# Four-layer graph network over 4096 nodes, sparse gathers or dense attention

A Trainium2 kernel in raw Bass, and a series of changes to it. Each change is traced through the code, then its result is given.

The kernel first scans the adjacency matrix in 32 tiles of 128 rows: SP loads, DVE forms keys and takes the top 24 neighbours per row with `max` and `match_replace`, and ACT sums squares as a check. DVE then computes a place for each row by degree, Pool scatters the rows into `sorted_rows`, and SP loads them back into `rows`. In the sparse path, for each of four layers, SP loads slot indices, Pool gathers neighbour rows from `tables[layer]`, and DVE, ACT and PE update `xs` (the last layer's sum goes to `h_s` alone), after which Pool scatters the new rows into the next table or `out`. Buffers alternate by tile parity `b`. Counting semaphores order the engines, and `Chain` counts DVE's own steps on `dve_step`.

## The inputs

The reference program's inputs, by name, type and shape:

~~~text
x: float32 [4096, 128]
adj: int32 [4096, 4096]
L1_gnn_Wq: float32 [128, 128]
L1_gnn_Wk: float32 [128, 128]
L1_gnn_Wv: float32 [128, 128]
L1_gnn_W1: float32 [128, 128]
L1_gnn_b1: float32 [128]
L1_gnn_W2: float32 [128, 128]
L1_gnn_b2: float32 [128]
L2_gnn_W: float32 [4, 128]
L2_gnn_b: float32 [4]
L3_gnn_W: float32 [128, 128]
L3_gnn_a: float32 [256, 1]
~~~

## The kernel

This version passes the check below. Parts that the changes do not touch are left out, as marked.

~~~python
from contextlib import ExitStack, contextmanager
import concourse.bass as bass
from concourse import mybir
F32 = mybir.dt.float32
BF16 = mybir.dt.bfloat16
I32 = mybir.dt.int32
U32 = mybir.dt.uint32
ALU = mybir.AluOpType
ACT = mybir.ActivationFunctionType
AX = mybir.AxisListType
P = 128
LN_EPS = 1e-5
NEG_BIG = 1.0e6
NEG_INF = -9.0e15
SLOPE = 0.2
HEADS = 4
LAYERS = 4
SLOTS = 24
GROUP = 512
TOP = 8
PAD_BIAS = -1.0e30
RUNS = [(0, 23), (1, 15), (2, 13), (4, 12), (8, 10), (16, 8), (20, 7), (24, 6)]
W_NODE = SLOTS
W_X = 32
def wait_alone(eng, sem, value, passed):
    eng.wait_ge(sem, value)
    eng.sem_inc(passed, 1)
class Chain:
    def __init__(self, eng, sem):
        self.eng, self.sem, self.n, self.steps = eng, sem, 0, 0
    def __call__(self, ins, passed=None):
        ins.then_inc(self.sem, 1)
        self.n = self.n + 1
        self.steps += 1
        if passed is None:
            self.eng.wait_ge(self.sem, self.n)
        else:
            wait_alone(self.eng, self.sem, self.n, passed)
    @contextmanager
    def loop(self, count, steps, first=0):
        start, seen = self.n, self.steps
        with self.eng.Fori(first, first + count) as i:
            self.n = start + (i - first) * steps
            yield i
        self.n = start + count * steps
        assert self.steps - seen == steps, (self.steps - seen, steps)
        self.steps = seen + count * steps
def later(t):
    return not (isinstance(t, int) and t < 2)
def over_tiles(body, loop, tiles):
    total = [0, 0]
    ends = [first for first, _ in RUNS[1:]] + [tiles]
# ... lines 53 to 63 left out
def slots_of(tiles):
    total = [0, 0]
    ends = [first for first, _ in RUNS[1:]] + [tiles]
    for (first, slots), end in zip(RUNS, ends):
        for t in range(first, end):
            total[t % 2] += slots
    return total
def build(nc, x, adj, Wq, Wk, Wv, W1, b1, W2, b2, W2h, b2h, W3, a3, out):
    N, D = x.shape
    T = N // P
    CH = N // 512
    Q = N // 1024
    x_rows = x.rearrange("(t p) d -> p t d", p=P)
    out_rows = out.rearrange("(t p) d -> p t d", p=P)
    with ExitStack() as ctx:
        def sb(name, shape, dt=F32):
            return ctx.enter_context(nc.sbuf_tensor(name, shape, dt))
        def pb(name, shape):
            return ctx.enter_context(nc.psum_tensor(name, shape, F32))
        def sem(name):
            return ctx.enter_context(nc.semaphore(name))
# ... lines 85 to 139 left out
        C = SLOTS + 1
        CT = C * T
# ... lines 142 to 184 left out
        tables = [nc.dram_tensor(f"table{layer}", (N + 1, widths[layer]), F32).ap() for layer in range(LAYERS)]
        sorted_rows = nc.dram_tensor("sorted_rows", (N, W_X + D), U32).ap()
# ... lines 187 to 205 left out
        def sems(name, *layers):
            return {layer: sem(f"{name}{layer}") for layer in layers or range(LAYERS)}
# ... lines 208 to 274 left out
        pad_row_ready = sem("pad_row_ready")
        node_zeroed = sem("node_zeroed")
        node_ready = sem("node_ready")
        iota_ready = sem("iota_ready")
        classes_ready = sem("classes_ready")
        scan_done = sem("scan_done")
        dve_passed = sem("dve_passed")
        pool_passed = sem("pool_passed")
        final_ready = sems("final_ready", 3)
        block = ctx.enter_context(nc.Block())
        WEIGHTS = 16 * 13
        heads = [0, 1, HEADS, 1]
        @block.sync
        def _(sp):
            sp.dma_start(xs, x_rows).then_inc(x_in, 16)
            for dst, src in ((wq, Wq), (wk, Wk), (wv, Wv), (w1, W1), (w2, W2), (w3, W3)):
                sp.dma_start(dst[:, :], src).then_inc(weights_in, 16)
# ... lines 292 to 294 left out
            sp.dma_start(b2_rows[:, :], b2.partition_broadcast(P)).then_inc(weights_in, 16)
            sp.dma_start(head_cols[:, :], W2h.rearrange("k d -> d k"), allow_slow_non_contiguous=True).then_inc(weights_in, 16)
            sp.dma_start(head_bias[:, :], b2h.partition_broadcast(P)).then_inc(weights_in, 16)
            sp.dma_start(w0_rows[:, :], W2h[0, :].partition_broadcast(P)).then_inc(weights_in, 16)
            for b in range(2):
                sp.dma_start(adj_bufs[:, b, :], adj[b * P:(b + 1) * P, :]).then_inc(scan_in[b], 16)
            with sp.Fori(1, T // 2) as half:
                for b in range(2):
                    sp.wait_ge(keys_made, 2 * half + b - 1)
                    sp.wait_ge(squares_done, 2 * half + b - 1)
                    sp.dma_start(adj_bufs[:, b, :], adj[bass.ds((2 * half + b) * P, P), :]).then_inc(scan_in[b], 16)
            sp.wait_ge(table0_ready, T)
            sp.dma_start(tables[0][0:N, :].rearrange("(t p) d -> p t d", p=P), hs[:, :, :]).then_inc(table0_in, 16)
            sp.wait_ge(pad_row_ready, 1)
            for layer in range(LAYERS):
                sp.dma_start(tables[layer][N:N + 1, :], table_pad[:, 0:widths[layer]]).then_inc(pads_in, 16)
            sp.wait_ge(rows_scattered, 16 * T)
            sp.dma_start(rows[:, :, :], sorted_rows.rearrange("(t p) w -> p t w", p=P)).then_inc(rows_sorted, 16)
            sp.wait_ge(table0_in, 16)
            sp.wait_ge(pads_in, 16 * LAYERS)
            def sparse():
                all_slots = slots_of(T)
                for layer in range(LAYERS):
                    def body(t, b, half, slots, done):
                        if not later(t):
                            if layer:
                                sp.wait_ge(gather_in[b], 16 * layer * all_slots[b])
                        else:
                            sp.wait_ge(gather_in[b], 16 * (done - slots + layer * all_slots[b]))
                        sp.dma_start(slots_s[:, b, :], rows[:, bass.ds(t, 1), 0:SLOTS].rearrange("p o k -> p (o k)"))\
                            .then_inc(slots_in[b], 16)
                    over_tiles(body, lambda count, first: sp.Fori(first, first + count), T)
                for b in range(2):
                    sp.wait_ge(scattered[b], 16 * LAYERS * (T // 2))
            def dense():
                sp.dma_start(xs, x_rows).then_inc(x_again, 16)
                for layer in range(LAYERS):
                    if layer:
                        sp.wait_ge(adj_free, layer * T)
                    sp.dma_start(adj_tile, adj[0:P, :]).then_inc(adj_in, 16)
                    with sp.Fori(1, T) as t:
                        sp.wait_ge(adj_free, layer * T + t)
                        sp.dma_start(adj_tile, adj[bass.ds(t * P, P), :]).then_inc(adj_in, 16)
                sp.wait_ge(x_updated, LAYERS * T)
                sp.dma_start(out_rows, xs).then_inc(out_done, 16)
                sp.wait_ge(out_done, 16)
            sp.wait_ge(flag_ready, 1)
# ... lines 342 to 347 left out
        def _(pool):
# ... lines 349 to 362 left out
            pool.iota(iota_n, [[1, N]], base=1, channel_multiplier=0,
                      allow_small_or_imprecise_dtypes=True).then_inc(iota_ready, 1)
            pool.memset(table_pad[:, :], 0.0).then_inc(pad_row_ready, 1)
            pool.memset(rows[:, :, SLOTS:W_X], 0).then_inc(node_zeroed, 1)
# ... lines 367 to 369 left out
            pool.iota(class_iota.rearrange("p (c t) -> p c t", t=T), [[-1, C], [0, T]], base=SLOTS,
                      channel_multiplier=0, allow_small_or_imprecise_dtypes=True).then_inc(classes_ready, 1)
            pool.wait_ge(node_ready, 1)
            pool.wait_ge(places_ready, 1)
            for t in range(T):
                pool.indirect_dma_start(sorted_rows, bass.IndirectOffsetOnAxis(ap=place_u[:, t:t + 1], axis=0),
                                        rows[:, t, :], None).then_inc(rows_scattered, 16)
            def sparse():
                for layer in range(LAYERS):
                    width = widths[layer]
                    pool.wait_ge(pads_in, 16 * LAYERS)
                    if layer == 0:
                        pool.wait_ge(table0_in, 16)
                    else:
                        for b in range(2):
                            pool.wait_ge(scattered[b], 16 * layer * (T // 2))
                    ready = {0: row_ready, 1: row_ready, 2: q_copied, 3: final_ready}[layer][layer]
                    def scatter(t, b):
                        wait_alone(pool, ready, t + 1, pool_passed)
                        last = layer == LAYERS - 1
                        dst, columns = (out, D) if last else (tables[layer + 1], widths[layer + 1])
                        pool.indirect_dma_start(dst, bass.IndirectOffsetOnAxis(ap=node_s[:, b, :], axis=0),
                                                h_s[:, b, 0:columns], None).then_inc(scattered[b], 16)
                    def body(t, b, half, slots, done):
                        if later(t):
                            pool.wait_ge(gather_used, t - 1 + layer * T)
                        wait_alone(pool, slots_in[b], 16 * (half + 1 + layer * (T // 2)), pool_passed)
                        for k in range(slots):
                            pool.indirect_dma_start(gathered[b][:, k * width:(k + 1) * width], None, tables[layer],
                                                    bass.IndirectOffsetOnAxis(ap=slots_s[:, b, k:k + 1], axis=0))\
                                .then_inc(gather_in[b], 16)
                        if later(t):
                            scatter(t - 2, b)
                    over_tiles(body, lambda count, first: pool.Fori(first, first + count), T)
                    scatter(T - 2, 0)
                    scatter(T - 1, 1)
# ... lines 406 to 412 left out
        def _(pe):
            pe.wait_ge(ident_ready, 3)
            pe.wait_ge(weights_in, WEIGHTS)
            for i, w in enumerate((wq, wk, wv, w3)):
                mm = pe.transpose(ps_t[:, i * P:(i + 1) * P], w[:, :], ident[:, :])
            mm.then_inc(wT_ready, 1)
            pe.wait_ge(wT_copied, 1)
            pe.matmul(ps_e[:, 0:D], wT[:, 0, :], wT[:, 1, :], start=True, stop=True)
            pe.matmul(ps_acc[:, 0:D], wT[:, 2, :], w1[:, :], start=True, stop=True)
            pe.matmul(ps_f[:, 0:2], wT[:, 3, :], a_cols[:, :], start=True, stop=True)
            pe.wait_ge(weights_squared, 6)
            pe.matmul(ps_f[:, 64:72], ones[:, :], weight_squares[:, :], start=True, stop=True).then_inc(products_ready, 1)
            pe.wait_ge(products_copied, 1)
            pe.wait_ge(consts_ready, 5)
# ... lines 427 to 436 left out
            def transpose_rows(layer):
                with pe.Fori(0, T) as t:
                    pe.wait_ge(h_ready[layer], t + 1)
                    pe.transpose(ps_t[:, 0:P], h_tile[:, :], ident[:, :]).then_inc(hT_ready[layer], 1)
                pe.wait_ge(h_stored[layer], T + 1)
# ... lines 442 to 478 left out
            def dense():
                transpose_rows(0)
                with pe.Fori(0, T) as t:
                    with pe.Fori(0, P) as r:
                        pe.wait_ge(mask_ready, t + 1)
                        for q in range(Q):
                            pe.wait_ge(quarters_used, (t * P + r) * Q + q + 1)
                            for half in range(2):
                                c = 2 * q + half
                                mm = pe.matmul(ps_big[:, 2 * (q % 2) + half, :],
                                               ident_b[:, bass.ds(r, 1)].to_broadcast([P, P]),
                                               mask_b[:, c * 512:(c + 1) * 512], start=True, stop=True)
                            mm.then_inc(quarters_ready, 1)
                    pe.wait_ge(maxT_ready, t + 1)
                    pe.transpose(ps_t[:, 0:P], maxT[:, :], ident[:, :]).then_inc(max_ready, 1)
                for layer in range(1, LAYERS):
                    transpose_rows(layer)
                    with pe.Fori(0, T) as t:
                        if layer == 1:
                            pe.matmul(ps_t[:, 0:P], w_qk[:, :], hT[:, bass.ds(t * P, P)], start=True,
                                      stop=True).then_inc(lhs_product[layer], 1)
                        if layer == 3:
                            pe.wait_ge(lhs_made[layer], t + 1)
                            pe.matmul(ps_t[:, 0:1], queries[:, 0, :], w_a[:, 0:1], start=True,
                                      stop=True).then_inc(lhs_product[layer], 1)
                        attend(layer, t, lambda k: w_a2[:, :] if layer == 3 else queries[:, k, :], probs)
                        finish(layer, t)
            def sparse():
                for layer in range(LAYERS):
                    following = layer + 1
                    if layer == 1:
                        pe.wait_ge(row_used[0], T)
                        pe.wait_ge(q_copied[0], T)
                        pe.matmul(ps_t[:, 0:P], w_qk[:, :], hT[:, N - P:N], start=True, stop=True)\
                            .then_inc(lhs_product[layer], 1)
                        attend(layer, 0, lambda k: queries[:, 0, :], zero_probs)
                        pe.wait_ge(zero_ready, 1)
                    def finish_first(t, b):
                        if layer in (1, 3):
                            pe.wait_ge(u_ready[layer], t + 1)
                            pe.transpose(ps_uT[:, 0:P], u_s[:, b, :], ident[:, :]).then_inc(uT_ready[layer], 1)
                            pe.wait_ge(uT_copied[layer], t + 1)
                            if layer == 1:
                                pe.matmul(ps_hid[:, 0:P], w_v1[:, :], uT_s[:, b, :], start=True,
                                          stop=True).then_inc(hid_ready[layer], 1)
                            else:
                                pe.matmul(ps_delta[:, 0:P], uT_s[:, b, :], w3[:, :], start=True,
                                          stop=True).then_inc(delta_ready[layer], 1)
                    def finish_last(t, b):
                        if layer == 1:
                            pe.wait_ge(hid_copied[layer], t + 1)
                            pe.matmul(ps_delta[:, 0:D], hid_s[:, b, :], w2[:, :], start=True,
                                      stop=True).then_inc(delta_ready[layer], 1)
                    def prepare(t, b):
                        if following == LAYERS:
                            return
                        pe.wait_ge(row_ready[layer], t + 1)
                        if following >= 2:
                            mm = pe.matmul(ps_acc[:, 0:D], ones[:, :], h_s[:, b, 0:D],
                                           start=isinstance(t, int) and t == 0, stop=isinstance(t, int) and t == T - 1)
                        if following != 2:
                            if following == 1 and not (isinstance(t, int) and t == 0):
                                pe.wait_ge(row_used[layer], t)
                            mm = pe.transpose(ps_hT[:, 0:P], h_s[:, b, 0:D], ident[:, :])
                        mm.then_inc(rowT_ready[layer], 1)
                        if following != 2:
                            pe.wait_ge(rowT_copied[layer], t + 1)
                            if not (isinstance(t, int) and t == 0):
                                pe.wait_ge(q_copied[layer], t)
                            columns, w = (D, w_qk) if following == 1 else (2, w_a)
                            pe.matmul(ps_t[:, 0:columns], hT_s[:, b, :], w[:, 0:columns], start=True,
                                      stop=True).then_inc(row_q_ready[layer], 1)
                    def body(t, b, half, slots, done):
                        finish_first(t, b)
                        if not (isinstance(t, int) and t == 0):
                            prepare(t - 1, 1 - b)
                        finish_last(t, b)
                    over_tiles(body, lambda count, first: pe.Fori(first, first + count), T)
                    prepare(T - 1, 1)
# ... lines 558 to 564 left out
        def _(act):
            def row_tile(a, t):
                return a[:, bass.ds(t, 1), :].rearrange("p o d -> p (o d)")
            def row_std(layer):
                act.wait_ge(var_ready[layer], 1)
                act.activation(std[:, :], var[:, :], ACT.Sqrt).then_inc(std_ready[layer], 1)
            def normalise(layer):
                if layer:
                    row_std(layer)
                    act.wait_ge(norm_ready[layer], 1)
                with act.Fori(0, T) as t:
                    act.wait_ge(h_stored[layer], t + 1)
                    if layer:
                        act.activation(h_tile[:, :], row_tile(xs, t), ACT.Relu, bias=shift[:, bass.ds(t, 1)],
                                       scale=rstd[:, bass.ds(t, 1)]).then_inc(h_ready[layer], 1)
                    else:
                        act.activation(h_tile[:, :], row_tile(hs, t), ACT.Copy).then_inc(h_ready[layer], 1)
            def finish(layer, n):
                if layer == 1:
                    act.wait_ge(hid_ready[layer], n + 1)
                    act.activation(hid_tile[:, :], ps_f[:, 0:P], ACT.Relu, bias=b1_col[:, :]).then_inc(hid_copied[layer], 1)
                if layer == 3:
                    act.wait_ge(elu_in[layer], n + 1)
                    act.activation(hid_tile[:, :], sum_tile[:, :], ACT.Exp).then_inc(elu_exp[layer], 1)
            def attend(layer, t, scores, probs):
                act.wait_ge(rowmax_ready[layer], t + 1)
                act.activation(probs, scores, ACT.Exp, bias=negmax[:, :],
                               accum_out=denom[:, :]).then_inc(probs_ready[layer], 1)
                for c in range(CH):
                    act.wait_ge(pT_ready[layer], t * CH + c + 1)
                    if c >= 2:
                        act.wait_ge(pv_done[layer], t * CH + c - 1)
                    act.activation(pT[:, c % 2, :], ps_big[:, 2 + c % 2, :], ACT.Copy).then_inc(pT_copied[layer], 1)
# ... lines 598 to 607 left out
            with act.Fori(0, T // 2) as half:
                for b in range(2):
                    act.wait_ge(scan_in[b], 16 * (half + 1))
                    act.activation(square_out[:, :], adj_bufs[:, b, :], ACT.Square, bias=minus_half[:, :],
                                   accum_out=square_sums[:, bass.ds(2 * half + b, 1)]).then_inc(squares_done, 1)
                    act.wait_ge(squares_done, 2 * half + b + 1)
            def dense():
                normalise(0)
                for layer in range(1, LAYERS):
                    normalise(layer)
                    with act.Fori(0, T) as t:
                        attend(layer, t, scores, probs)
                        finish(layer, t)
            def sparse():
                for layer in range(LAYERS):
                    following = layer + 1
                    if layer == 1:
                        attend(layer, 0, zero_scores, zero_probs)
                    def row_h(t, b):
                        if following == LAYERS:
                            return
                        act.wait_ge(row_norm_ready[layer], t + 1)
                        if later(t):
                            act.wait_ge(rowT_ready[layer], t - 1)
                            if following != 3:
                                act.wait_ge(row_used[layer], t - 1)
                        act.activation(h_s[:, b, 0:D], row_tile(xs, t), ACT.Relu, bias=shift_s[:, b, :],
                                       scale=rstd_s[:, b, :]).then_inc(row_ready[layer], 1)
                        if following != 2:
                            act.wait_ge(rowT_ready[layer], t + 1)
                            act.activation(hT_s[:, b, :], ps_hT[:, 0:P], ACT.Copy).then_inc(rowT_copied[layer], 1)
                            act.wait_ge(row_q_ready[layer], t + 1)
                            if following == 1:
                                act.activation(row_tile(q_rows, t), ps_t[:, 0:P], ACT.Copy)\
                                    .then_inc(q_copied[layer], 1)
                            else:
                                act.activation(f1_rows[:, bass.ds(t, 1)], ps_t[:, 0:1], ACT.Copy)
                                act.activation(h_s[:, b, D:D + 1], ps_t[:, 1:2], ACT.Copy)\
                                    .then_inc(q_copied[layer], 1)
                    def row_deviation(t, b):
                        if following == LAYERS:
                            return
                        act.wait_ge(bn_ready[layer], t + 1)
                        act.activation(std_s[:, b, :], mv_s[:, b, 1:2], ACT.Sqrt,
                                       bias=eps_col[:, :]).then_inc(row_std_ready[layer], 1)
                    def body(t, b, half, slots, done):
                        first = isinstance(t, int) and t == 0
                        if layer:
                            act.wait_ge(sparse_scores[layer], t + 1)
                            act.activation(prob_s[:, b, 0:slots], score_s[:, b, 0:slots], ACT.Exp, bias=negmax_s[:, b, :],
                                           accum_out=denom_s[:, b, :]).then_inc(sparse_probs[layer], 1)
                        if not first:
                            row_deviation(t - 1, 1 - b)
                        if layer in (1, 3):
                            act.wait_ge(uT_ready[layer], t + 1)
                            act.activation(uT_s[:, b, :], ps_uT[:, 0:P], ACT.Copy).then_inc(uT_copied[layer], 1)
                        if not first:
                            row_h(t - 1, 1 - b)
                        if layer == 1:
                            act.wait_ge(hid_ready[layer], t + 1)
                            act.activation(hid_s[:, b, :], ps_hid[:, 0:P], ACT.Relu,
                                           bias=b1_col[:, :]).then_inc(hid_copied[layer], 1)
                        if layer == 3:
                            act.wait_ge(delta_ready[layer], t + 1)
                            act.activation(hid_s[:, b, :], ps_delta[:, 0:P], ACT.Exp).then_inc(elu_exp[layer], 1)
                    over_tiles(body, lambda count, first: act.Fori(first, first + count), T)
                    row_deviation(T - 1, 1)
                    row_h(T - 1, 1)
# ... lines 676 to 682 left out
        def _(dve):
            step = Chain(dve, dve_step)
            def row_tile(a, t):
                return a[:, bass.ds(t, 1), :].rearrange("p o d -> p (o d)")
            dve.wait_ge(ident_ready, 3)
            dve.wait_ge(wT_ready, 1)
            dve.tensor_copy(wT[:, :, :].rearrange("p a d -> p (a d)"), ps_t[:, :]).then_inc(wT_copied, 1)
            dve.wait_ge(products_ready, 1)
            step(dve.tensor_copy(w_qk[:, :], ps_e[:, 0:D]))
            step(dve.tensor_copy(w_v1[:, :], ps_acc[:, 0:D]))
            step(dve.tensor_copy(w_a[:, :], ps_f[:, 0:2]))
            dve.tensor_scalar(w_a2[:, :], ones[:, :], w_a[:, 1:2], None, ALU.mult).then_inc(products_copied, 1)
            dve.wait_ge(consts_ready, 5)
            step(dve.tensor_copy(totals[:, :], ps_f[:, 64:72]))
# ... lines 697 to 711 left out
                dve.tensor_scalar(var[:, :], var[:, :], 1.0 / D, LN_EPS, ALU.mult, ALU.add).then_inc(var_ready[layer], 1)
                dve.wait_ge(std_ready[layer], 1)
                step(dve.reciprocal(rstd[:, :], std[:, :]))
                dve.scalar_tensor_tensor(out=shift[:, :], in0=mean[:, :], scalar=-0.5, in1=rstd[:, :],
                                         op0=ALU.mult, op1=ALU.mult).then_inc(norm_ready[layer], 1)
            def row_stats():
                with dve.Fori(0, T) as t:
                    dve.bn_stats(row_tile(stats, t), row_tile(xs, t)).then_inc(dve_step, 1)
                step.n = step.n + T
                dve.wait_ge(dve_step, step.n)
            def normalise(layer):
                if layer:
                    row_stats()
                    layer_stats(layer)
                dve.sem_inc(h_stored[layer], 1)
                with dve.Fori(0, T) as t:
                    dve.wait_ge(h_ready[layer], t + 1)
                    dve.tensor_copy(row_tile(hs, t), h_tile[:, :])
                    dve.wait_ge(hT_ready[layer], t + 1)
                    dve.tensor_copy(hT[:, bass.ds(t * P, P)], ps_t[:, 0:P]).then_inc(h_stored[layer], 1)
                    dve.wait_ge(h_stored[layer], t + 2)
            def finish(layer, n, x_tile):
                if layer == 2:
                    dve.scalar_tensor_tensor(out=x_tile, in0=u_tile[:, :], scalar=rdenom[:, :], in1=x_tile,
                                             op0=ALU.mult, op1=ALU.add).then_inc(x_updated, 1)
                    dve.wait_ge(x_updated, layer * T + n + 1)
                    return
                dve.tensor_scalar(u_tile[:, :], u_tile[:, :], rdenom[:, :], None, ALU.mult).then_inc(u_ready[layer], 1)
                dve.wait_ge(uT_ready[layer], n + 1)
                dve.tensor_copy(uT_tile[:, :], ps_e[:, 0:P]).then_inc(uT_copied[layer], 1)
                dve.wait_ge(delta_ready[layer], n + 1)
                if layer == 1:
                    step(dve.tensor_tensor(sum_tile[:, :], ps_e[:, 0:D], b2_rows[:, :], ALU.add))
                    dve.scalar_tensor_tensor(out=x_tile, in0=sum_tile[:, :], scalar=0.0, in1=x_tile,
                                             op0=ALU.max, op1=ALU.add).then_inc(x_updated, 1)
                else:
                    dve.tensor_scalar(sum_tile[:, :], ps_f[:, 0:D], 0.0, None, ALU.min).then_inc(elu_in[layer], 1)
                    dve.wait_ge(elu_exp[layer], n + 1)
                    step(dve.tensor_scalar(hid_tile[:, :], hid_tile[:, :], -1.0, None, ALU.add))
                    step(dve.scalar_tensor_tensor(out=sum_tile[:, :], in0=ps_f[:, 0:D], scalar=0.0,
                                                  in1=hid_tile[:, :], op0=ALU.max, op1=ALU.add))
                    dve.tensor_tensor(x_tile, x_tile, sum_tile[:, :], ALU.add).then_inc(x_updated, 1)
                dve.wait_ge(x_updated, layer * T + n + 1)
            def find_neighbours():
                dve.wait_ge(iota_ready, 1)
                with step.loop(T // 2, 16) as half:
                    for b in range(2):
                        t = 2 * half + b
                        key = work[:, b, :]
                        dve.wait_ge(scan_in[b], 16 * (half + 1))
                        dve.tensor_tensor(key, adj_bufs[:, b, :], iota_n, ALU.mult).then_inc(keys_made, 1)
                        wait_alone(dve, keys_made, t + 1, dve_passed)
                        for g in range(N // GROUP):
                            top = dve.max(cand[:, b, 0, g * TOP:(g + 1) * TOP], key[:, g * GROUP:(g + 1) * GROUP])
                        step(top)
                        step(dve.tensor_reduce(group_full[:, bass.ds(t, 1)], cand[:, b, 0, TOP - 1:G8:TOP], AX.X, ALU.max),
                             dve_passed)
                        for i in range(SLOTS // TOP):
                            tops = top24[:, b, i * TOP:(i + 1) * TOP]
                            step(dve.max(tops, cand[:, b, i % 2, :]), dve_passed)
                            if i < SLOTS // TOP - 1:
                                step(dve.match_replace(cand[:, b, 1 - i % 2, :], tops, cand[:, b, i % 2, :], 0.0),
                                     dve_passed)
                        step(dve.tensor_copy(row_tile(keys, t), top24[:, b, :]))
            def sort_rows():
                dve.sem_inc(scan_done, 1)
                flat_keys = keys[:, :, :].rearrange("p t k -> p (t k)")
                step(dve.tensor_scalar(filled, flat_keys, 0.0, None, ALU.is_gt))
                step(dve.tensor_reduce(degree[:, :], filled.rearrange("p (t k) -> p t k", k=SLOTS), AX.X, ALU.add))
                step(dve.scalar_tensor_tensor(out=filled, in0=filled, scalar=-(N + 1.0), in1=flat_keys,
                                              op0=ALU.mult, op1=ALU.add))
                step(dve.tensor_scalar(filled, filled, float(N), 0.0, ALU.add, ALU.max))
                dve.wait_ge(node_ready, 1)
                step(dve.tensor_scalar(rows[:, :, 0:SLOTS], filled.rearrange("p (t k) -> p t k", k=SLOTS), float(N),
                                       None, ALU.min))
                dve.wait_ge(classes_ready, 1)
                step(dve.tensor_tensor(onehot.rearrange("p (c t) -> p c t", t=T),
                                       class_iota.rearrange("p (c t) -> p c t", t=T),
                                       degree[:, :].unsqueeze(1).to_broadcast([P, C, T]), ALU.is_equal))
                dve.tensor_copy(onehot_b[:, :], onehot).then_inc(onehot_ready, 1)
                dve.wait_ge(prefix_ready, 1)
                h2 = CT // 2
                step(dve.tensor_copy(class_total.rearrange("p (a b) -> p a b", a=2), ps_big[:, 2:4, 0:h2]))
                src, n, reach = class_total, 0, 1
                while reach < CT:
                    dst = run_sum[n % 2]
                    dve.tensor_copy(dst[:, 0:reach], src[:, 0:reach])
                    step(dve.tensor_tensor(dst[:, reach:], src[:, reach:], src[:, 0:CT - reach], ALU.add))
                    src, n, reach = dst, n + 1, 2 * reach
                step(dve.tensor_tensor(src, src, class_total, ALU.subtract))
                step(dve.tensor_tensor(src.rearrange("p (a b) -> p a b", a=2), src.rearrange("p (a b) -> p a b", a=2),
                                       ps_big[:, 0:2, 0:h2], ALU.add))
                step(dve.tensor_tensor(src, src, onehot, ALU.mult))
                step(dve.tensor_reduce(place[:, :], src.rearrange("p (c t) -> p t c", t=T), AX.X, ALU.add))
                dve.tensor_copy(place_u[:, :], place[:, :]).then_inc(places_ready, 1)
                step(dve.tensor_reduce(bad_cols[:, 4:5], group_full[:, :], AX.X, ALU.max))
                step(dve.tensor_reduce(bad_cols[:, 5:6], keys[:, :, SLOTS - 1], AX.X, ALU.max))
                dve.wait_ge(squares_done, T)
                step(dve.tensor_scalar(square_sums[:, :], square_sums[:, :], N / 4.0, None, ALU.not_equal))
                step(dve.tensor_reduce(bad_cols[:, 6:7], square_sums[:, :], AX.X, ALU.max))
                dve.wait_ge(rows_sorted, 16)
                full = filled.rearrange("p (t k) -> p t k", k=SLOTS)
                step(dve.tensor_scalar(full, rows[:, :, 0:SLOTS], float(N), None, ALU.not_equal))
                step(dve.tensor_scalar(pad_bias[:, :, :], full, -PAD_BIAS, PAD_BIAS, ALU.mult, ALU.add))
                step(dve.tensor_scalar(no_nbr[:, :], full[:, :, 0], -1.0, 1.0, ALU.mult, ALU.add))
                ends = [first for first, _ in RUNS[1:]] + [T]
                for i, ((first, slots), end) in enumerate(zip(RUNS, ends)):
                    step(dve.tensor_reduce(bad_cols[:, 7 + i:8 + i], full[:, first:end, slots], AX.X, ALU.max))
                step(dve.tensor_reduce(bad_cols[:, 7 + len(RUNS):8 + len(RUNS)], no_nbr[:, 0:T - 1], AX.X, ALU.max))
                step(dve.tensor_scalar(bad_cols[:, :], bad_cols[:, :], 0.0, None, ALU.is_gt))
                dve.tensor_reduce(bad_col[:, :], bad_cols[:, :], AX.X, ALU.add).then_inc(bad_ready, 1)
                dve.wait_ge(bad_summed, 1)
                dve.tensor_copy(bad_flag[:, :], ps_f[:, 0:1]).then_inc(flag_ready, 1)
# ... lines 825 to 877 left out
            def dense():
# ... lines 879 to 900 left out
                STEPS = [0, 1 + 1, 3 + 3 * CH * HEADS + 1, 1 + 3 * CH + 1]
                FINISH = [0, 1, 0, 2]
# ... lines 903 to 916 left out
            def sparse():
                all_slots = slots_of(T)
                for layer in range(LAYERS):
                    following = layer + 1
                    width = widths[layer]
                    if layer == 1:
                        dve.wait_ge(lhs_product[layer], 1)
                        dve.tensor_copy(queries[:, 0, :], ps_t[:, 0:P]).then_inc(lhs_ready[layer], 1)
                        dve.sem_inc(banks_used[layer], 2)
                        for c in range(CH):
# ... lines 927 to 941 left out
                    def gathered_rows(b, slots):
                        return gathered[b][:, 0:slots * width].rearrange("p (k w) -> p k w", w=width)
                    def score(t, b, slots, done):
                        g = gathered_rows(b, slots)
                        dve.wait_ge(gather_in[b], 16 * (done + layer * all_slots[b]))
                        if layer == 0:
                            dve.tensor_reduce(sum_s[:, b, :], g.rearrange("p k d -> p d k"), AX.X, ALU.max)\
                                .then_inc(gather_used, 1)
                            dve.wait_ge(gather_used, t + 1 + layer * T)
                            step(dve.tensor_tensor(row_tile(xs, t), row_tile(xs, t), sum_s[:, b, :], ALU.add), dve_passed)
                            return
                        sc, tmp = score_s[:, b, 0:slots], prob_s[:, b, 0:slots]
                        if layer < 3:
                            w = weighted[:, 0:slots * D].rearrange("p (k d) -> p k d", d=D)
                            step(dve.tensor_tensor(w, g, q_rows[:, bass.ds(t, 1), :].to_broadcast([P, slots, D]), ALU.mult))
                            step(dve.tensor_reduce(sc, w, AX.X, ALU.add))
# ... lines 958 to 963 left out
                        step(dve.tensor_tensor(sc, sc, row_tile(pad_bias, t)[:, 0:slots], ALU.add))
                        dve.tensor_reduce(negmax_s[:, b, :], sc, AX.X, ALU.max, negate=True).then_inc(sparse_scores[layer], 1)
                    def weigh(t, b, slots):
                        if layer == 0:
# ... lines 968 to 977 left out
                        dve.scalar_tensor_tensor(out=u_s[:, b, :], in0=zero_row[:, :], scalar=no_nbr[:, bass.ds(t, 1)],
                                                 in1=sum_s[:, b, :], op0=ALU.mult, op1=ALU.add).then_inc(u_ready[layer], 1)
                    def update(t, b, before_it):
                        x_tile = row_tile(xs, t)
                        delta = ps_delta[:, 0:D]
                        if layer == 1:
                            dve.wait_ge(delta_ready[layer], t + 1)
                            step(dve.tensor_tensor(sum_s[:, b, :], delta, b2_rows[:, :], ALU.add))
                            step(dve.scalar_tensor_tensor(out=x_tile, in0=sum_s[:, b, :], scalar=0.0, in1=x_tile,
                                                          op0=ALU.max, op1=ALU.add), dve_passed)
                        if layer == 2:
                            dve.wait_ge(u_ready[layer], t + 1)
                            step(dve.tensor_tensor(x_tile, x_tile, u_s[:, b, :], ALU.add), dve_passed)
                        if layer == 3:
                            dve.wait_ge(elu_exp[layer], t + 1)
                            step(dve.tensor_scalar(hid_s[:, b, :], hid_s[:, b, :], 1.0, -1.0, ALU.min, ALU.add))
                            step(dve.scalar_tensor_tensor(out=sum_s[:, b, :], in0=delta, scalar=0.0, in1=hid_s[:, b, :],
                                                          op0=ALU.max, op1=ALU.add))
                            if later(t):
                                dve.wait_ge(scattered[b], 16 * (before_it + layer * (T // 2)))
                            dve.tensor_copy(node_s[:, b, :], node_of(t))
                            dve.tensor_tensor(h_s[:, b, 0:D], x_tile, sum_s[:, b, :], ALU.add).then_inc(final_ready[layer], 1)
                            return
                        step(dve.bn_stats(bn_s[:, b, :], x_tile), dve_passed)
                        dve.bn_aggr(mv_s[:, b, :], bn_s[:, b, :]).then_inc(bn_ready[layer], 1)
                    def norm(t, b, before_it):
                        if following == LAYERS:
                            return
                        dve.wait_ge(row_std_ready[layer], t + 1)
                        step(dve.reciprocal(rstd_s[:, b, :], std_s[:, b, :]))
                        if later(t):
                            dve.wait_ge(scattered[b], 16 * (before_it + layer * (T // 2)))
                        dve.tensor_copy(node_s[:, b, :], node_of(t))
                        dve.scalar_tensor_tensor(out=shift_s[:, b, :], in0=mv_s[:, b, 0:1], scalar=-1.0,
                                                 in1=rstd_s[:, b, :], op0=ALU.mult, op1=ALU.mult)\
                            .then_inc(row_norm_ready[layer], 1)
                    def node_of(t):
                        return rows[:, bass.ds(t, 1), W_NODE:W_NODE + 1].rearrange("p o k -> p (o k)")
                    def prepare(t, b):
                        if following == 1:
                            dve.wait_ge(row_ready[layer], t + 1)
                            dve.tensor_copy(row_tile(hs, t), h_s[:, b, 0:D])
                            dve.wait_ge(rowT_copied[layer], t + 1)
                            dve.tensor_copy(hT[:, bass.ds(t * P, P)], ps_hT[:, 0:P]).then_inc(row_used[layer], 1)
                        if following == 2:
                            dve.wait_ge(row_ready[layer], t + 1)
                            dve.tensor_tensor(row_tile(q_rows, t), h_s[:, b, 0:D], w0_rows[:, :], ALU.mult)\
                                .then_inc(row_used[layer], 1)
                    def body(t, b, half, slots, done):
                        first = isinstance(t, int) and t == 0
                        score(t, b, slots, done)
                        before_it = half if b == 0 else half
                        if b == 0:
                            before_it = half - 1
                        if not first:
                            update(t - 1, 1 - b, before_it)
                        weigh(t, b, slots)
                        if not first:
                            norm(t - 1, 1 - b, before_it)
                            prepare(t - 1, 1 - b)
# ... lines 1038 to 1054 left out
_INS = ['x', 'adj', 'L1_gnn_Wq', 'L1_gnn_Wk', 'L1_gnn_Wv', 'L1_gnn_W1', 'L1_gnn_b1', 'L1_gnn_W2', 'L1_gnn_b2',
        'L2_gnn_W', 'L2_gnn_b', 'L3_gnn_W', 'L3_gnn_a']
_OUTS = [((4096, 128), 'float32')]
def kernel(**inputs):
# ... lines 1059 to 1064 left out
    for name in _INS:
        a = _np.ascontiguousarray(inputs[name])
        arrays[f"in_{name}_dram"] = a
        args.append(nc.dram_tensor(f"in_{name}_dram", a.shape, _mybir.dt.from_np(a.dtype), kind="ExternalInput").ap())
    for i, (shape, dtype) in enumerate(_OUTS):
        dt = _mybir.dt.from_np(_np.dtype(dtype))
        args.append(nc.dram_tensor(f"out_{i}_dram", shape, dt, kind="ExternalOutput").ap())
# ... lines 1072 to 1076 left out
~~~

## The check

Each version is built for the chip and then run in the instruction-level simulator with its race detector on. The run must end, and the outputs must be finite and agree with the reference within bounds. A version can fail by a data race (a PSUM bank conflict among them), a semaphore race, a deadlock, NaN or inf, wrong values, a read of memory that it has not written, or a refusal by the build. The simulator fills memory that was never written with NaN and refuses most reads of bytes that still belong to an earlier tile.

## Change 1, to the kernel above

~~~diff
--- before.py
+++ after.py
@@ -310,8 +310,6 @@
                 sp.dma_start(tables[layer][N:N + 1, :], table_pad[:, 0:widths[layer]]).then_inc(pads_in, 16)
             sp.wait_ge(rows_scattered, 16 * T)
             sp.dma_start(rows[:, :, :], sorted_rows.rearrange("(t p) w -> p t w", p=P)).then_inc(rows_sorted, 16)
-            sp.wait_ge(table0_in, 16)
-            sp.wait_ge(pads_in, 16 * LAYERS)
             def sparse():
                 all_slots = slots_of(T)
                 for layer in range(LAYERS):
@@ -377,7 +375,6 @@
             def sparse():
                 for layer in range(LAYERS):
                     width = widths[layer]
-                    pool.wait_ge(pads_in, 16 * LAYERS)
                     if layer == 0:
                         pool.wait_ge(table0_in, 16)
                     else:
@@ -385,7 +382,8 @@
                             pool.wait_ge(scattered[b], 16 * layer * (T // 2))
                     ready = {0: row_ready, 1: row_ready, 2: q_copied, 3: final_ready}[layer][layer]
                     def scatter(t, b):
-                        wait_alone(pool, ready, t + 1, pool_passed)
+                        pool.wait_ge(ready, t + 1)
+                        pool.wait_ge(pads_in, 16 * LAYERS)
                         last = layer == LAYERS - 1
                         dst, columns = (out, D) if last else (tables[layer + 1], widths[layer + 1])
                         pool.indirect_dma_start(dst, bass.IndirectOffsetOnAxis(ap=node_s[:, b, :], axis=0),
~~~

The change removes the SP waits on `table0_in` and `pads_in` and the Pool wait on `pads_in` at each layer's start, and makes `scatter` wait on `ready`, then on `pads_in`, in place of `wait_alone`. Two things are to be checked: whether every gather from `tables[0]` is ordered after the write of its pad row, and whether each scatter reads `h_s` and `node_s` only after `ready` reaches `t + 1`.

In layer 0 Pool waits on `table0_in`, and the gathers of tiles 0, 1 and 2 are issued before the first `scatter` reaches `pads_in`. SP issues the four pad-row DMAs ahead of `sp.dma_start(rows[:, :, :], ...)` on one queue. That load spans 128 partitions; by the Trainium skill's page "DMA: Bandwidth & Descriptors" it uses all 16 engines, and each engine's semaphore write lands only after every earlier write from that engine. So `rows_sorted` at 16 means that the pad rows have landed. DVE waits for it before `flag_ready`, SP waits on `flag_ready` before the slot loads, and every gather waits on `slots_in[b]`.

In `scatter`, both waits stand before the DMA in Pool's stream. `row_ready` counts ACT's writes of `h_s[:, b, 0:D]`, `q_copied[2]` follows column `D`, and `final_ready` follows DVE's sum. DVE copies `node_s` ahead of `row_norm_ready`, which ACT awaits, or ahead of the final sum on its FIFO queue. `pads_in` reaches 4 × 16 = 64 without any help from a scatter, so that wait is met, and `ready` lets Pool read finished tiles.

Verdict: it passes the check.

Result: the version passed the check.

## Change 2, on top of change 1

~~~diff
--- before.py
+++ after.py
@@ -28,14 +28,13 @@
 class Chain:
     def __init__(self, eng, sem):
         self.eng, self.sem, self.n, self.steps = eng, sem, 0, 0
-    def __call__(self, ins, passed=None):
+    def __call__(self, ins, carried=None):
         ins.then_inc(self.sem, 1)
+        if carried:
+            self.eng.wait_ge(*carried)
         self.n = self.n + 1
         self.steps += 1
-        if passed is None:
-            self.eng.wait_ge(self.sem, self.n)
-        else:
-            wait_alone(self.eng, self.sem, self.n, passed)
+        self.eng.wait_ge(self.sem, self.n)
     @contextmanager
     def loop(self, count, steps, first=0):
         start, seen = self.n, self.steps
@@ -278,8 +277,6 @@
         iota_ready = sem("iota_ready")
         classes_ready = sem("classes_ready")
         scan_done = sem("scan_done")
-        dve_passed = sem("dve_passed")
-        pool_passed = sem("pool_passed")
         final_ready = sems("final_ready", 3)
         block = ctx.enter_context(nc.Block())
         WEIGHTS = 16 * 13
@@ -382,16 +379,17 @@
                             pool.wait_ge(scattered[b], 16 * layer * (T // 2))
                     ready = {0: row_ready, 1: row_ready, 2: q_copied, 3: final_ready}[layer][layer]
                     def scatter(t, b):
+                        pool.wait_ge(pads_in, 16 * LAYERS)
                         pool.wait_ge(ready, t + 1)
-                        pool.wait_ge(pads_in, 16 * LAYERS)
                         last = layer == LAYERS - 1
                         dst, columns = (out, D) if last else (tables[layer + 1], widths[layer + 1])
                         pool.indirect_dma_start(dst, bass.IndirectOffsetOnAxis(ap=node_s[:, b, :], axis=0),
                                                 h_s[:, b, 0:columns], None).then_inc(scattered[b], 16)
                     def body(t, b, half, slots, done):
+                        pool.wait_ge(pads_in, 16 * LAYERS)
+                        pool.wait_ge(slots_in[b], 16 * (half + 1 + layer * (T // 2)))
                         if later(t):
                             pool.wait_ge(gather_used, t - 1 + layer * T)
-                        wait_alone(pool, slots_in[b], 16 * (half + 1 + layer * (T // 2)), pool_passed)
                         for k in range(slots):
                             pool.indirect_dma_start(gathered[b][:, k * width:(k + 1) * width], None, tables[layer],
                                                     bass.IndirectOffsetOnAxis(ap=slots_s[:, b, k:k + 1], axis=0))\
@@ -758,18 +756,20 @@
                         key = work[:, b, :]
                         dve.wait_ge(scan_in[b], 16 * (half + 1))
                         dve.tensor_tensor(key, adj_bufs[:, b, :], iota_n, ALU.mult).then_inc(keys_made, 1)
-                        wait_alone(dve, keys_made, t + 1, dve_passed)
+                        constant = (iota_ready, 1)
+                        dve.wait_ge(*constant)
+                        dve.wait_ge(keys_made, t + 1)
                         for g in range(N // GROUP):
                             top = dve.max(cand[:, b, 0, g * TOP:(g + 1) * TOP], key[:, g * GROUP:(g + 1) * GROUP])
                         step(top)
                         step(dve.tensor_reduce(group_full[:, bass.ds(t, 1)], cand[:, b, 0, TOP - 1:G8:TOP], AX.X, ALU.max),
-                             dve_passed)
+                             constant)
                         for i in range(SLOTS // TOP):
                             tops = top24[:, b, i * TOP:(i + 1) * TOP]
-                            step(dve.max(tops, cand[:, b, i % 2, :]), dve_passed)
+                            step(dve.max(tops, cand[:, b, i % 2, :]), constant)
                             if i < SLOTS // TOP - 1:
                                 step(dve.match_replace(cand[:, b, 1 - i % 2, :], tops, cand[:, b, i % 2, :], 0.0),
-                                     dve_passed)
+                                     constant)
                         step(dve.tensor_copy(row_tile(keys, t), top24[:, b, :]))
             def sort_rows():
                 dve.sem_inc(scan_done, 1)
@@ -946,7 +946,7 @@
                             dve.tensor_reduce(sum_s[:, b, :], g.rearrange("p k d -> p d k"), AX.X, ALU.max)\
                                 .then_inc(gather_used, 1)
                             dve.wait_ge(gather_used, t + 1 + layer * T)
-                            step(dve.tensor_tensor(row_tile(xs, t), row_tile(xs, t), sum_s[:, b, :], ALU.add), dve_passed)
+                            step(dve.tensor_tensor(row_tile(xs, t), row_tile(xs, t), sum_s[:, b, :], ALU.add))
                             return
                         sc, tmp = score_s[:, b, 0:slots], prob_s[:, b, 0:slots]
                         if layer < 3:
@@ -982,10 +982,10 @@
                             dve.wait_ge(delta_ready[layer], t + 1)
                             step(dve.tensor_tensor(sum_s[:, b, :], delta, b2_rows[:, :], ALU.add))
                             step(dve.scalar_tensor_tensor(out=x_tile, in0=sum_s[:, b, :], scalar=0.0, in1=x_tile,
-                                                          op0=ALU.max, op1=ALU.add), dve_passed)
+                                                          op0=ALU.max, op1=ALU.add), (iota_ready, 1))
                         if layer == 2:
                             dve.wait_ge(u_ready[layer], t + 1)
-                            step(dve.tensor_tensor(x_tile, x_tile, u_s[:, b, :], ALU.add), dve_passed)
+                            step(dve.tensor_tensor(x_tile, x_tile, u_s[:, b, :], ALU.add), (iota_ready, 1))
                         if layer == 3:
                             dve.wait_ge(elu_exp[layer], t + 1)
                             step(dve.tensor_scalar(hid_s[:, b, :], hid_s[:, b, :], 1.0, -1.0, ALU.min, ALU.add))
@@ -996,7 +996,7 @@
                             dve.tensor_copy(node_s[:, b, :], node_of(t))
                             dve.tensor_tensor(h_s[:, b, 0:D], x_tile, sum_s[:, b, :], ALU.add).then_inc(final_ready[layer], 1)
                             return
-                        step(dve.bn_stats(bn_s[:, b, :], x_tile), dve_passed)
+                        step(dve.bn_stats(bn_s[:, b, :], x_tile), (iota_ready, 1))
                         dve.bn_aggr(mv_s[:, b, :], bn_s[:, b, :]).then_inc(bn_ready[layer], 1)
                     def norm(t, b, before_it):
                         if following == LAYERS:
~~~

The change drops `dve_passed` and `pool_passed`, puts fixed-value waits before loop-valued ones in `Chain` and `find_neighbours`, and reorders the Pool waits. Two things are to be checked: whether `max`, `match_replace`, `bn_stats` and `bn_aggr` can directly follow a loop-valued wait, and whether Pool's indirect DMAs can directly follow the waits on `gather_used` and `ready` while still ordered after `pads_in` and `slots_in`.

The carried wait tests `iota_ready` for 1, which `find_neighbours` already awaits at its start, and it leaves `self.n` alone. The next wait tests `dve_step`. A tile makes 8 steps (last group `max`, `tensor_reduce`, three `max`, two `match_replace`, one copy), so two tiles give the declared 16. `keys_made` rises once per tile and is tested for `t + 1`. The Trainium skill's page "VectorE: DVE Perf Modes" lists a wait among what the sequencer handles alone, so the `max` behind it starts once the count is there. `bn_stats` likewise follows the step that wrote its `x_tile`, and `bn_aggr` follows `bn_stats`.

Pool's `body` passes `pads_in` at 64, then `slots_in[b]` at `16 * (half + 1 + layer * 16)`, then for `t` of 2 or more `gather_used` at `t - 1 + layer * 32`, which covers tile `t - 2`, the last user of `gathered[b]`. These counts only rise, so each still holds at the first gather. SP's slot load waits for the gathers of the preceding tile of that parity, already issued, so the new order closes no circle. `scatter` passes `pads_in`, then `ready`.

Verdict: it passes the check.

Result: the version passed the check.

## Change 3, to the kernel above

~~~diff
--- before.py
+++ after.py
@@ -715,10 +715,8 @@
                 dve.scalar_tensor_tensor(out=shift[:, :], in0=mean[:, :], scalar=-0.5, in1=rstd[:, :],
                                          op0=ALU.mult, op1=ALU.mult).then_inc(norm_ready[layer], 1)
             def row_stats():
-                with dve.Fori(0, T) as t:
-                    dve.bn_stats(row_tile(stats, t), row_tile(xs, t)).then_inc(dve_step, 1)
-                step.n = step.n + T
-                dve.wait_ge(dve_step, step.n)
+                with step.loop(T, 1) as t:
+                    step(dve.bn_stats(row_tile(stats, t), row_tile(xs, t)))
             def normalise(layer):
                 if layer:
                     row_stats()
@@ -760,18 +758,19 @@
                         key = work[:, b, :]
                         dve.wait_ge(scan_in[b], 16 * (half + 1))
                         dve.tensor_tensor(key, adj_bufs[:, b, :], iota_n, ALU.mult).then_inc(keys_made, 1)
-                        wait_alone(dve, keys_made, t + 1, dve_passed)
+                        dve.wait_ge(keys_made, t + 1)
+                        dve.wait_ge(iota_ready, 1)
                         for g in range(N // GROUP):
                             top = dve.max(cand[:, b, 0, g * TOP:(g + 1) * TOP], key[:, g * GROUP:(g + 1) * GROUP])
                         step(top)
-                        step(dve.tensor_reduce(group_full[:, bass.ds(t, 1)], cand[:, b, 0, TOP - 1:G8:TOP], AX.X, ALU.max),
-                             dve_passed)
+                        step(dve.tensor_reduce(group_full[:, bass.ds(t, 1)], cand[:, b, 0, TOP - 1:G8:TOP], AX.X, ALU.max))
                         for i in range(SLOTS // TOP):
                             tops = top24[:, b, i * TOP:(i + 1) * TOP]
-                            step(dve.max(tops, cand[:, b, i % 2, :]), dve_passed)
+                            dve.wait_ge(iota_ready, 1)
+                            step(dve.max(tops, cand[:, b, i % 2, :]))
                             if i < SLOTS // TOP - 1:
-                                step(dve.match_replace(cand[:, b, 1 - i % 2, :], tops, cand[:, b, i % 2, :], 0.0),
-                                     dve_passed)
+                                dve.wait_ge(iota_ready, 1)
+                                step(dve.match_replace(cand[:, b, 1 - i % 2, :], tops, cand[:, b, i % 2, :], 0.0))
                         step(dve.tensor_copy(row_tile(keys, t), top24[:, b, :]))
             def sort_rows():
                 dve.sem_inc(scan_done, 1)
~~~

The change moves `row_stats` into `step.loop` with a wait per tile, and in `find_neighbours` replaces `wait_alone` and `dve_passed` with plain waits and fixed waits on `iota_ready`. Two things are to be checked: whether each `bn_stats` in the loop can follow the loop-valued wait on `dve_step`, and whether every `max` and `match_replace` is still ordered after the step that feeds it.

`step.loop(T, 1)` runs `Fori(0, 32)` with `self.n = start + i`. Each call increments `dve_step` at the `bn_stats` of tile i and waits for `start + i + 1`, a count that this same instruction completes. On exit `self.n` is `start + 32`, the total that `step.n = step.n + T` gave, and the assertion compares one step with the declared one. Each `bn_stats` reads its own tile of `xs` and writes its own tile of `stats`, so the waits between two of them merely separate them, and the last one takes the place of the removed `dve.wait_ge(dve_step, step.n)` ahead of the reads of `stats`.

In `find_neighbours`, `keys_made` rises once per tile, and `dve.wait_ge(keys_made, t + 1)` stands before the eight group `max` instructions that read `key`. `step(top)` waits for the eighth, and DVE's queue is FIFO, so `cand[:, b, 0, :]` is complete. Each `max` into `tops` is awaited by its own `step` before `match_replace` reads `tops`, and that one is awaited before the next `max` reads `cand[:, b, 1 - i % 2, :]`. The waits on `iota_ready` are met from the start and are not steps: 8 per tile still make 16 per `half`.

Verdict: it passes the check.

Result: the version passed the check.

## Change 4, to the kernel above

~~~diff
--- before.py
+++ after.py
@@ -391,9 +391,10 @@
                         pool.indirect_dma_start(dst, bass.IndirectOffsetOnAxis(ap=node_s[:, b, :], axis=0),
                                                 h_s[:, b, 0:columns], None).then_inc(scattered[b], 16)
                     def body(t, b, half, slots, done):
+                        pool.wait_ge(slots_in[b], 16 * (half + 1 + layer * (T // 2)))
                         if later(t):
                             pool.wait_ge(gather_used, t - 1 + layer * T)
-                        wait_alone(pool, slots_in[b], 16 * (half + 1 + layer * (T // 2)), pool_passed)
+                        pool.wait_ge(pads_in, 16 * LAYERS)
                         for k in range(slots):
                             pool.indirect_dma_start(gathered[b][:, k * width:(k + 1) * width], None, tables[layer],
                                                     bass.IndirectOffsetOnAxis(ap=slots_s[:, b, k:k + 1], axis=0))\
@@ -514,20 +515,21 @@
                         attend(layer, 0, lambda k: queries[:, 0, :], zero_probs)
                         pe.wait_ge(zero_ready, 1)
                     def finish_first(t, b):
+                        block_b = slice(b * P, (b + 1) * P)
                         if layer in (1, 3):
                             pe.wait_ge(u_ready[layer], t + 1)
-                            pe.transpose(ps_uT[:, 0:P], u_s[:, b, :], ident[:, :]).then_inc(uT_ready[layer], 1)
+                            pe.transpose(ps_uT[:, block_b], u_s[:, b, :], ident[:, :]).then_inc(uT_ready[layer], 1)
                             pe.wait_ge(uT_copied[layer], t + 1)
                             if layer == 1:
-                                pe.matmul(ps_hid[:, 0:P], w_v1[:, :], uT_s[:, b, :], start=True,
+                                pe.matmul(ps_hid[:, block_b], w_v1[:, :], uT_s[:, b, :], start=True,
                                           stop=True).then_inc(hid_ready[layer], 1)
                             else:
-                                pe.matmul(ps_delta[:, 0:P], uT_s[:, b, :], w3[:, :], start=True,
+                                pe.matmul(ps_delta[:, block_b], uT_s[:, b, :], w3[:, :], start=True,
                                           stop=True).then_inc(delta_ready[layer], 1)
                     def finish_last(t, b):
                         if layer == 1:
                             pe.wait_ge(hid_copied[layer], t + 1)
-                            pe.matmul(ps_delta[:, 0:D], hid_s[:, b, :], w2[:, :], start=True,
+                            pe.matmul(ps_delta[:, b * P:(b + 1) * P], hid_s[:, b, :], w2[:, :], start=True,
                                       stop=True).then_inc(delta_ready[layer], 1)
                     def prepare(t, b):
                         if following == LAYERS:
~~~

The change has PE write `ps_uT`, `ps_hid` and `ps_delta` at the column block of parity `b`, and has Pool's `body` wait on `slots_in`, `gather_used` and `pads_in` without `wait_alone`. Two things are to be checked: whether each gather still starts only after `slots_in` and `gather_used` reach their values, and whether the ACT and DVE reads of those three buffers take the columns that PE wrote.

Pool's `body` passes `slots_in[b]` at `16 * (half + 1 + layer * 16)`, then for `t` of 2 or more `gather_used` at `t - 1 + layer * 32`, then `pads_in` at 64. All three stand before the first `indirect_dma_start`, and the counts only rise, so each gather has its indices and a free `gathered[b]`.

For an odd tile `b` is 1, and PE writes the transpose of `u_s[:, 1, :]` to columns 128 to 255 of `ps_uT`. ACT still runs `act.activation(uT_s[:, b, :], ps_uT[:, 0:P], ACT.Copy)`, so it copies columns 0 to 127, which hold the preceding even tile. The same split hits `ps_hid[:, 0:P]` in layer 1, `ps_delta[:, 0:P]` in layer 3's `Exp`, and DVE's `delta = ps_delta[:, 0:D]`.

Those columns were written for the even tile before, so the values are finite, and `uT_ready`, `hid_ready` and `delta_ready` still order the reads. In layers 1 and 3, 16 of 32 tiles, 2048 of 4096 rows, receive their predecessor's update, and `out` carries those rows.

Verdict: it gives wrong values.

Result: the version gave wrong values.

~~~text
output 0 (4096, 128): relative error 1.677e-01 (under 2e-2 is asked for); farthest at (2441, 82): 6.317793369293213 for 2.4629366397857666
~~~
